# A change to a kernel

A Trainium2 kernel in Tile for eight cores. Each change is traced through the code before it is run; then its result is given, and at the end why.

## The inputs

From the reference program:

~~~python
kernel_name = 'mk_adaln_d1_jaxref_r4_683526'
~~~

The reference program's inputs, by name, type and shape, before any split over the cores:

~~~text
L0_attn_hidden_states: bfloat16 [8, 512, 256]
L0_attn_Wq: bfloat16 [256, 256]
L0_attn_Wk_down: bfloat16 [64, 256]
L0_attn_Wv_down: bfloat16 [64, 256]
L0_attn_q_to_latent: bfloat16 [16, 16, 64]
L0_attn_v_up: bfloat16 [16, 64, 16]
L0_attn_Wout: bfloat16 [256, 256]
L0_ffn_gate_w: bfloat16 [16, 256]
L0_ffn_up_w: bfloat16 [16, 1024, 256]
L0_ffn_up_b: bfloat16 [16, 1024]
L0_ffn_gw: bfloat16 [16, 1024, 256]
L0_ffn_gb: bfloat16 [16, 1024]
L0_ffn_down_w: bfloat16 [16, 256, 1024]
L0_ffn_down_b: bfloat16 [16, 256]
L0_ffn_sh_gate_w: bfloat16 [512, 256]
L0_ffn_sh_up_w: bfloat16 [512, 256]
L0_ffn_sh_down_w: bfloat16 [256, 512]
L0_c: bfloat16 [8, 256]
L0_wmod: bfloat16 [256, 1536]
~~~

## The kernel

This version passes the check below.

~~~python
from contextlib import ExitStack
import numpy as np
from concourse import mybir
import concourse.bass as bass
from concourse.libnrt import CoreAddress, get_dma_mask_from_physical, logical_to_physical_core_id
AF = mybir.ActivationFunctionType
ALU = mybir.AluOpType
AX = mybir.AxisListType
BF = mybir.dt.bfloat16
F16 = mybir.dt.float16
F32 = mybir.dt.float32
I32 = mybir.dt.int32
G8 = [list(range(8))]
NP = 4
LIMIT = 55.0
GRID = [-90.0, -17.0, -8.0, -4.0, -2.0, -1.0, 0.0, 0.25, 0.5, 0.75, 1.0, 1.25, 1.5, 2.0, 4.0, 8.0, 17.5]
def input_shard_spec():
    c = ("core_a", "core_b", "hbm")
    return {
        "L0_attn_hidden_states": (c, None, None),
        "L0_c": (c, None),
        "L0_ffn_up_w": (c, None, None),
        "L0_ffn_up_b": (c, None),
        "L0_ffn_gw": (c, None, None),
        "L0_ffn_gb": (c, None),
        "L0_ffn_down_w": (c, None, None),
        "L0_ffn_down_b": (c, None),
    }
def _pack(cols, dt):
    off, parts, o = {}, [], 0
    for n, a in cols.items():
        off[n] = (o, a.shape[1])
        o += a.shape[1]
        parts.append(a)
    return np.ascontiguousarray(np.concatenate(parts, 1)).astype(dt), off
def _consts():
    p = np.arange(128)
    c, e, k = p // 32, (p // 16) % 2, p % 16
    e2, b2 = p // 64, p % 64
    early = {
    }
    early["hms"] = 0.125 * ((p // 16)[:, None] == np.arange(8)[None])
    early["hm"] = ((p // 16)[:, None] == np.arange(32)[None]).astype(float)
    h = {}
    h["comb"] = ((e[:, None] == e[None]) & (k[:, None] == k[None])).astype(float)
    h["combh"] = -0.5 * h["comb"]
    h["esum"] = ((e[:, None] == e[None]) & (c[:, None] == 0)).astype(float)
    h["tri"] = ((e2[:, None] == e2[None]) & (b2[:, None] < b2[None])).astype(float)
    h["blk1"] = (e2[:, None] == e2[None]).astype(float)
    h["iota"] = np.tile(np.arange(512.0)[None], (128, 1))
    h["sid"] = np.repeat((p[:, None] + 128 * np.arange(4)[None]), 64, axis=1).astype(float)
    s4 = np.zeros((128, 32))
    for r in range(4):
        s4[r] = (np.arange(32) // 16) == (r % 2)
    h["sel4"] = s4
    h["blkb"] = (64.0 * b2)[:, None]
    f = {}
    f["pick"] = ((c[:, None] == 0) & (k[:, None] == 0) & (e[:, None] == e2[None])).astype(float)
    hh = np.arange(16)
    f["selq"] = (p[:, None] == 32 * (hh // 8) + hh % 8).astype(float)
    f["selk"] = (p[:, None] == 64 + 32 * (hh // 8) + hh % 8).astype(float)
    g = np.array(GRID)
    w = g[1:] - g[:-1]
    dlo = np.concatenate([[g[0]], g[1:16] - g[:15]])
    dst = np.concatenate([[w[0]], w[1:] - w[:-1]])
    f["tab"] = np.stack([dlo[k], dst[k]], 1)
    f["thr0"] = g[k][:, None]
    f["kv"] = (k / 16.0)[:, None]
    f["stepv"] = np.tile(np.array([1.0 / 16**n for n in range(1, NP)])[None], (128, 1))
    return _pack(early, np.float32), _pack(h, np.float16), _pack(f, np.float32)
def kernel(tc, ins, outs):
    nc = tc.nc
    V, S, P, T = nc.vector, nc.scalar, nc.gpsimd, nc.tensor
    I = {k.replace("L0_attn_", "").replace("L0_ffn_", "").replace("L0_", ""): v for k, v in ins.items()}
    out = outs[0]
    (etab, eoff), (htab, hoff), (ftab, foff) = _consts()
    edram = nc.inline_tensor(etab)
    hdr = nc.inline_tensor(htab)
    fdr = nc.inline_tensor(ftab)
    pid = nc.gpsimd.partition_id()
    with (
        tc.sbuf_pool(name="w", bufs=1) as W,
        tc.sbuf_pool(name="wk", bufs=2) as K2,
        tc.sbuf_pool(name="ex", bufs=5) as EX,
        tc.sbuf_pool(name="sl", bufs=1) as K1,
        tc.sbuf_pool(name="gx", bufs=8) as GX,
        tc.psum_pool(name="sm", bufs=2) as PA,
        tc.psum_pool(name="cx", bufs=2) as PC,
        tc.tile_pool(name="dr", bufs=1, space=bass.MemoryType.DRAM) as DR,
        ExitStack() as late,
    ):
        early = ExitStack()
        PB = early.enter_context(tc.psum_pool(name="big", bufs=2))
        def big(dt=F32):
            return PB.tile([128, 2, 512], F32, name="big")
        def tp():
            return PA.tile([128, 1024], BF, name="tp", tag="sm")
        def acc(shape, name="acc"):
            return PA.tile(shape, F32, name=name, tag="sm")
        npair = [0]
        def pair():
            npair[0] += 1
            if npair[0] % 3:
                return bank()[:], bank()[:]
            a0 = PC.tile([128, 512], F32, name="cxa", tag="cx")
            a1 = PC.tile([128, 512], F32, name="cxb", tag="cx")
            return a0[:], a1[:]
        cT = W.tile([128, 2], BF, name="cT")
        mhalf = W.tile([128, 4], F32, name="mhalf")
        V.memset(mhalf[:], -0.5)
        S.activation(W.tile([1, 1], F32, name="warm")[:], mhalf[0:1, 0:1], AF.Exp)
        x = W.tile([128, 4, 256], BF, name="x")
        wmA = W.tile([128, 2, 512], BF, name="wmA")
        wmB = W.tile([128, 2, 1024], BF, name="wmB")
        wqT = W.tile([128, 2, 256], BF, name="wqT")
        wkn = W.tile([64, 256], BF, name="wkn")
        wvn = W.tile([64, 256], BF, name="wvn")
        ql = W.tile([128, 2, 64], BF, name="ql")
        vu = W.tile([64, 16, 16], BF, name="vu")
        woT = W.tile([128, 2, 256], BF, name="woT")
        won = W.tile([128, 2, 256], BF, name="won")
        xT = W.tile([128, 2, 512], BF, name="xT")
        gwb = W.tile([128, 2, 16], BF, name="gwb")
        gw2n = W.tile([2, 256], BF, name="gw2n")
        biT = W.tile([128, 2, 16], BF, name="biT")
        ctE = W.tile([128, etab.shape[1]], F32, name="ctE")
        ctH = W.tile([128, htab.shape[1]], F16, name="ctH")
        ctF = W.tile([128, ftab.shape[1]], F32, name="ctF")
        hs = I["hidden_states"][0].rearrange("(a p) d -> p a d", p=128)
        wmd = I["wmod"].rearrange("(k p) j -> p k j", p=128)
        nc.sync.dma_start(out=x[:], in_=hs)
        with nc.allow_non_contiguous_dma(reason="256 elements"):
            nc.scalar.dma_start(out=cT[:], in_=I["c"].rearrange("o (k p) -> p (o k)", p=128))
        nc.scalar.dma_start(out=wmA[:], in_=wmd[:, :, 0:512])
        nc.sync.dma_start(out=ql[:], in_=I["q_to_latent"].rearrange("h d l -> (h d) l").rearrange("(k p) l -> p k l", p=128))
        nc.sync.dma_start(out=wkn[:], in_=I["Wk_down"][:, :])
        nc.sync.dma_start_transpose(wqT[:], I["Wq"][:, :])
        nc.gpsimd.dma_start(out=vu[:], in_=I["v_up"].rearrange("h l d -> l h d"))
        nc.sync.dma_start(out=ctE[:], in_=edram[:])
        nc.sync.dma_start(out=wvn[:], in_=I["Wv_down"][:, :])
        nc.sync.dma_start(out=wmB[:], in_=wmd[:, :, 512:1536])
        nc.sync.dma_start_transpose(woT[:], I["Wout"][:, :])
        nc.sync.dma_start_transpose(gwb[:], I["gate_w"][:, :])
        nc.sync.dma_start(out=won[:], in_=I["Wout"].rearrange("(k p) h -> p k h", p=128))
        nc.sync.dma_start_transpose(xT[:], I["hidden_states"][0])
        def cf(n):
            if n in eoff:
                o, wd = eoff[n]
                return ctE[:, o:o + wd]
            o, wd = foff[n]
            return ctF[:, o:o + wd]
        def ch(n):
            o, wd = hoff[n]
            return ctH[:, o:o + wd]
        upT = [W.tile([128, 2, 1024], BF, name=f"upT{e}") for e in range(2)]
        gnT = [W.tile([128, 2, 1024], BF, name=f"gnT{e}") for e in range(2)]
        dnT = [W.tile([128, 8, 256], BF, name=f"dnT{e}") for e in range(2)]
        sgT = W.tile([128, 2, 512], BF, name="sgT")
        suT = W.tile([128, 2, 512], BF, name="suT")
        sdT = W.tile([128, 4, 256], BF, name="sdT")
        nc.sync.dma_start(out=ctF[:], in_=fdr[:])
        nc.sync.dma_start(out=ctH[:], in_=hdr[:])
        nc.sync.dma_start_transpose(sgT[:], I["sh_gate_w"][:, :])
        nc.sync.dma_start_transpose(suT[:], I["sh_up_w"][:, :])
        nc.sync.dma_start_transpose(sdT[:], I["sh_down_w"][:, :])
        nc.sync.dma_start_transpose(biT[:, 0:1, :], I["up_b"].rearrange("e (f p) -> (e f) p", p=128))
        nc.sync.dma_start_transpose(biT[:, 1:2, :], I["gb"].rearrange("e (f p) -> (e f) p", p=128))
        for e in range(2):
            nc.sync.dma_start_transpose(gnT[e][:], I["gw"][e])
            nc.sync.dma_start_transpose(upT[e][:], I["up_w"][e])
            nc.sync.dma_start_transpose(dnT[e][:], I["down_w"][e])
        dbB = W.tile([128, 512], BF, name="dbB")
        nc.sync.dma_start(out=dbB[:], in_=I["down_b"].rearrange("(o e) d -> o (e d)", o=1).to_broadcast([128, 512]))
        dd = DR.tile([4096, 256], BF, name="dd")
        idb = W.tile([128, 128], BF, name="idb")
        idf = W.tile([128, 128], F32, name="idf")
        P.memset(idb[:], 0.0)
        P.affine_select(out=idb[:], in_=idb[:], pattern=[[-1, 128]], compare_op=ALU.not_equal, fill=1.0, base=0, channel_multiplier=1)
        P.tensor_copy(idf[:], idb[:])
        onef = W.tile([128, 128], F32, name="onef")
        P.memset(onef[:], 1.0)
        cf32 = W.tile([128, 2], F32, name="cf32")
        V.tensor_copy(cf32[:], cT[:])
        ce = W.tile([128, 2], F32, name="ce")
        S.activation(ce[:], cf32[:], AF.Exp, scale=-1.0)
        V.tensor_scalar(ce[:], ce[:], 1.0, None, op0=ALU.add)
        V.reciprocal(ce[:], ce[:])
        scf = W.tile([128, 2], F32, name="scf")
        V.tensor_tensor(scf[:], cf32[:], ce[:], op=ALU.mult)
        scT = W.tile([128, 2, 2], BF, name="scT")
        V.tensor_copy(scT[:, :, 0], scf[:])
        V.tensor_tensor(scT[:, :, 1], scf[:], scT[:, :, 0], op=ALU.subtract)
        mod = W.tile([128, 12], F32, name="mod")
        modp = W.tile([128, 12], F32, name="modp")
        def modcols(lo, n, src):
            pm = acc([128, 12, 2])
            for j in range(n):
                for k in range(2):
                    T.matmul(pm[:, j, :], lhsT=src[:, k, j * 128:(j + 1) * 128], rhs=scT[:, k, :], start=(k == 0), stop=(k == 1))
            V.reduce_sum(mod[:, lo:lo + n], pm[:, 0:n, :], axis=AX.X)
            V.tensor_scalar(modp[:, lo:lo + n], mod[:, lo:lo + n], 1.0, None, op0=ALU.add)
        modcols(0, 4, wmA)
        def guard4(dst, src, half):
            V.tensor_scalar(half, src, 0.0, 0.5, op0=ALU.is_ge, op1=ALU.subtract)
            V.tensor_tensor(dst, src, half, op=ALU.mult)
            V.scalar_tensor_tensor(dst, dst, 0.125, half, op0=ALU.max, op1=ALU.mult)
        gaG = W.tile([128, 256], F32, name="gaG")
        sbB = W.tile([128, 256], F32, name="sbB")
        cbB = W.tile([128, 256], F32, name="cbB")
        gbG = W.tile([128, 256], F32, name="gbG")
        gb4 = W.tile([128, 256], F32, name="gb4")
        gbs = W.tile([128, 256], F32, name="gbs")
        scB = W.tile([128, 2, 2, 128], BF, name="scB")
        def row(lo, dst):
            pb_ = acc([128, 256])
            for i in range(4):
                T.matmul(pb_[:], lhsT=scB[:, i // 2, i % 2, :], rhs=wmB[:, i // 2, lo:lo + 256], start=(i == 0), stop=(i == 3))
            if dst is cbB:
                S.activation(dst[:], pb_[:], AF.Copy, bias=1.0)
            elif dst is sbB:
                S.copy(dst[:], pb_[:])
            else:
                gbt = K2.tile([128, 256], F32, name="gbt")
                guard4(dst[:], pb_[:], gbt[:])
        def late_gb():
            if True:
                gbt = K2.tile([128, 256], F32, name="gbt")
                P.tensor_scalar(gbt[:], gbs[:], 0.0, 0.5, op0=ALU.is_ge, op1=ALU.subtract)
                P.tensor_tensor(gbs[:], gbs[:], gbt[:], op=ALU.mult)
                P.tensor_scalar(gbs[:], gbs[:], 0.125, None, op0=ALU.max)
                P.tensor_tensor(gbG[:], gbs[:], gbt[:], op=ALU.mult)
        def late_cols():
            modcols(4, 6, wmB[:, :, 0:768])
            V.tensor_copy(scB[:], scT[:].unsqueeze(3).to_broadcast([128, 2, 2, 128]))
        def late_ga():
            row(0, gaG)
            V.scalar_tensor_tensor(wog[:], woT[:], 4.0, gaG[:].unsqueeze(1).to_broadcast([128, 2, 256]), op0=ALU.mult, op1=ALU.mult)
        def late_b():
            row(256, sbB)
            row(512, cbB)
        def late_sdg():
            P.tensor_scalar(gb4[:], gbG[:], 4.0, None, op0=ALU.mult)
            for f in range(4):
                P.tensor_tensor(sdg[:, f, :], sdT[:, f, :], gb4[:], op=ALU.mult)
        def transposed(dst, blocks, eng=None):
            t_ = tp()
            o = 0
            for b in blocks:
                rows, w_ = b.shape[0], b.shape[1]
                T.transpose(t_[0:w_, o:o + rows], b, idb[0:rows, 0:rows])
                o += rows
            n = blocks[0].shape[1]
            src = t_[0:n, 0:o]
            if eng is S:
                S.copy(dst, src)
            else:
                V.tensor_copy(dst, src)
        qlT = W.tile([64, 256], BF, name="qlT")
        wkf = W.tile([128, 2, 256], BF, name="wkf")
        wvf = W.tile([128, 2, 256], BF, name="wvf")
        transposed(qlT[:], [ql[:, k, :] for k in range(2)], S)
        for wn, rhs, dst in ((wkn, qlT[:], wkf), (wvn, vu[:].rearrange("p h d -> p (h d)"), wvf)):
            pf = big()[:, 0, :].rearrange("p (k n) -> p k n", k=2)
            for k in range(2):
                T.matmul(pf[:, k, :], lhsT=wn[:, k * 128:(k + 1) * 128], rhs=rhs, start=True, stop=True)
            S.copy(dst[:], pf)
        def ln_stats(src, n, mv, rs):
            for a in range(n):
                st = K2.tile([128, 6], F32, name="st")
                V.bn_stats(st[:], src(a))
                V.bn_aggr(mv[:, a, :], st[:])
            V.tensor_scalar(rs, mv[:, 0:n, 1], 1e-5, None, op0=ALU.add)
            P.tensor_tensor(rs, rs, mhalf[:, 0:n], op=ALU.pow)
        mv1 = W.tile([128, 4, 2], F32, name="mv1")
        rs1 = W.tile([128, 4], F32, name="rs1")
        ln_stats(lambda a: x[:, a, :], 4, mv1, rs1[:])
        xn = W.tile([128, 4, 256], BF, name="xn")
        for a in range(4):
            V.tensor_scalar(xn[:, a, :], x[:, a, :], mv1[:, a, 0:1], rs1[:, a:a + 1], op0=ALU.subtract, op1=ALU.mult)
        hT = W.tile([128, 2, 512], BF, name="hT")
        tph = tp()
        for k in range(2):
            for a in range(4):
                T.transpose(tph[:, k * 512 + a * 128:k * 512 + (a + 1) * 128], xn[:, a, k * 128:(k + 1) * 128], idb[:])
        V.tensor_scalar(hT[:, 0, :], tph[:, 0:512], modp[:, 2:3], mod[:, 0:1], op0=ALU.mult, op1=ALU.add)
        S.activation(hT[:, 1, :], tph[:, 512:1024], AF.Identity, scale=modp[:, 3:4], bias=mod[:, 1:2])
        QT = W.tile([128, 2, 512], BF, name="QT")
        KT = W.tile([128, 2, 512], BF, name="KT")
        def proj(wt, oc, ps_):
            for k in range(2):
                T.matmul(ps_[:], lhsT=wt[:, k, oc * 128:(oc + 1) * 128], rhs=hT[:, k, :], start=(k == 0), stop=(k == 1))
            return ps_[:]
        def cxt():
            return PC.tile([128, 512], F32, name="cxp", tag="cx")
        S.copy(QT[:, 0, :], proj(wqT, 0, cxt()))
        S.copy(KT[:, 0, :], proj(wkf, 0, cxt()))
        Qm = W.tile([128, 2, 8, 512], BF, name="Qm", tag="qa")
        lastmask, lastmm = [], []
        def mask_q(oc, h):
            lastmask[:] = [V.tensor_scalar(Qm[:, oc, h, :], QT[:, oc, :], cf("hms")[:, h:h + 1], None, op0=ALU.mult).ins]
        mask_q(0, 0)
        mask_q(0, 1)
        mask_q(0, 2)
        mask_q(0, 3)
        Va = W.tile([128, 4, 16, 17], BF, name="Va")
        vam = P.memset(Va[:, :, :, 16:17], 1.0)
        with tc.issue_after(vam.ins):
            zt = W.tile([128, 512], BF, name="zt")
            P.memset(zt[:], 0.0)
            for i in range(4):
                nc.sync.dma_start(out=dd[i * 1024:(i + 1) * 1024, :].rearrange("(p b a) d -> p b (a d)", p=128, b=4), in_=zt[:].unsqueeze(1).to_broadcast([128, 4, 512]))
            nc.gpsimd.dma_start(out=gw2n[:], in_=I["gate_w"][bass.ds(pid * 2, 2), :])
        wog = W.tile([128, 2, 256], BF, name="wog")
        sdg = W.tile([128, 4, 256], BF, name="sdg")
        gw2T = W.tile([128, 2, 2], BF, name="gw2T")
        bif = W.tile([128, 2, 16], F32, name="bif")
        gwm = W.tile([128, 2, 16], F32, name="gwm")
        gws = W.tile([128, 2, 16], F32, name="gws")
        GH = W.tile([128, 2, 16], F32, name="GH")
        gwc = W.tile([128, 2, 16], F32, name="gwc")
        gwx = W.tile([128, 2, 2, 16], BF, name="gwx")
        gac = W.tile([128, 2], F32, name="gac")
        gah = W.tile([128, 2], F32, name="gah")
        gg = W.tile([128, 2, 16], F32, name="gg")
        ggx = W.tile([128, 2, 2, 16], BF, name="ggx")
        w2x = W.tile([128, 2, 2, 16], BF, name="w2x")
        def late_small():
            for k in range(2):
                V.tensor_scalar(gwm[:, k, :], gwb[:, k, :], modp[:, 8 + k:9 + k], None, op0=ALU.mult)
                V.tensor_scalar(gws[:, k, :], gwb[:, k, :], mod[:, 6 + k:7 + k], None, op0=ALU.mult)
            yield
            pgh = acc([128, 2, 16])
            for i, g_ in enumerate((gwm, gws)):
                for k in range(2):
                    T.matmul(pgh[:, i, :], lhsT=onef[:], rhs=g_[:, k, :], start=(k == 0), stop=(k == 1))
            V.tensor_copy(GH[:], pgh[:])
            V.scalar_tensor_tensor(gwc[:], GH[:, 0, :].unsqueeze(1).to_broadcast([128, 2, 16]), -1.0 / 256, gwm[:], op0=ALU.mult, op1=ALU.add)
            V.tensor_copy(gwx[:, 0], gwc[:])
            V.tensor_tensor(gwx[:, 1], gwc[:], gwx[:, 0], op=ALU.subtract)
        def late_w2():
            guard4(gac[:], mod[:, 4:6], gah[:])
            for k in range(2):
                V.tensor_scalar(gg[:, k, :], gwc[:, k, :], gac[:, k:k + 1], 4.0, op0=ALU.mult, op1=ALU.mult)
            V.tensor_copy(ggx[:, 0], gg[:])
            V.tensor_tensor(ggx[:, 1], gg[:], ggx[:, 0], op=ALU.subtract)
            yield
            pw = acc([128, 2, 16])
            for oc in range(2):
                for i in range(4):
                    T.matmul(pw[:, oc, :], lhsT=won[:, i // 2, oc * 128:(oc + 1) * 128], rhs=ggx[:, i % 2, i // 2, :], start=(i == 0), stop=(i == 3))
            V.tensor_copy(w2x[:, 0], pw[:])
            V.tensor_tensor(w2x[:, 1], pw[:], w2x[:, 0], op=ALU.subtract)
        def late_bias():
            V.tensor_copy(bif[:], biT[:])
            transposed(gw2T[:].rearrange("p a b -> p (a b)"), [gw2n[:, k * 128:(k + 1) * 128] for k in range(2)])
        flag = W.tile([1, 1], I32, name="flag")
        E_ = mybir.EngineType
        slow = []
        def logit_bound():
            hm = W.tile([128, 32], BF, name="hm")
            V.tensor_copy(hm[:], cf("hm"))
            sq = W.tile([128, 4, 512], BF, name="sq", tag="act")
            for i in range(4):
                src = (QT, KT)[i // 2][:, i % 2, :]
                V.tensor_tensor(sq[:, i, :], src, src, op=ALU.mult)
            yield
            pn = acc([128, 512])
            for i in range(4):
                T.matmul(pn[32 * i:32 * i + 32, :], lhsT=hm[:], rhs=sq[:, i, :], start=True, stop=True, tile_position=(0, 32 * i))
            nrm = W.tile([128, 1], F32, name="nrm")
            V.reduce_max(nrm[:], pn[:], axis=AX.X)
            yield
            pnn = acc([16, 2])
            T.matmul(pnn[:, 0:1], lhsT=cf("selq"), rhs=nrm[:], start=True, stop=True)
            T.matmul(pnn[:, 1:2], lhsT=cf("selk"), rhs=nrm[:], start=True, stop=True)
            nq = W.tile([16, 2], F32, name="nq")
            V.tensor_copy(nq[:], pnn[:])
            over = W.tile([16, 1], F32, name="over")
            V.tensor_tensor(over[:], nq[:, 0:1], nq[:, 1:2], op=ALU.mult)
            V.tensor_scalar(over[:], over[:], 64.0 * LIMIT * LIMIT, None, op0=ALU.is_gt)
            yield
            pf_ = acc([1, 1])
            T.matmul(pf_[:], lhsT=onef[0:16, 0:1], rhs=over[:], start=True, stop=True)
            with nc.allow_low_precision(reason="a count of at most 16"):
                V.reduce_sum(flag[:], pf_[:], axis=AX.X)
        def behind(fn):
            def go():
                with tc.issue_after(lastmm[0]), tc.issue_after(lastmask[0]):
                    fn()
            return go
        def v_proj():
            for i in range(4):
                if i % 2 == 0:
                    pv = cxt()
                for k in range(2):
                    T.matmul(pv[:, (i % 2) * 256:(i % 2 + 1) * 256], lhsT=hT[:, k, i * 128:(i + 1) * 128], rhs=wvf[:, k, :], start=(k == 0), stop=(k == 1))
                if i % 2:
                    V.tensor_copy(Va[:, i - 1:i + 1, :, 0:16], pv[:].rearrange("p (i h d) -> p i h d", i=2, h=16))
            for h in range(4, 8):
                mask_q(0, h)
        def second_half():
            V.tensor_copy(QT[:, 1, :], proj(wqT, 1, acc([128, 512])))
            S.copy(KT[:, 1, :], proj(wkf, 1, acc([128, 512])))
            for h in range(8):
                mask_q(1, h)
        lb, sm, w2 = logit_bound(), late_small(), late_w2()
        def step(gen):
            return behind(lambda: next(gen, None))
        fill = [behind(v_proj), behind(second_half), behind(late_cols), behind(late_ga), step(sm), behind(late_b), step(sm), step(w2),
                None, step(w2), step(lb), None, step(lb), step(lb), step(lb)]
        x2 = W.tile([128, 4, 256], F32, name="x2")
        h2T = W.tile([128, 2, 512], BF, name="h2T")
        h2n = W.tile([128, 4, 256], BF, name="h2n")
        zz = W.tile([16, 2, 512], BF, name="zz")
        mv2 = W.tile([128, 4, 2], F32, name="mv2")
        rs2 = W.tile([128, 4], F32, name="rs2")
        def modulated(j):
            tm = K2.tile([128, 256], F32, name="tm")
            V.scalar_tensor_tensor(tm[:], x2[:, j, :], mv2[:, j, 0:1], cbB[:], op0=ALU.subtract, op1=ALU.mult)
            V.scalar_tensor_tensor(h2n[:, j, :], tm[:], rs2[:, j:j + 1], sbB[:], op0=ALU.mult, op1=ALU.add)
        cls_pool, lastexp = [], []
        NOSYNC = mybir.DependencyInfo(mybir.DependencyClass.NoSync, mybir.DependencyReason.DATA)
        units = []
        for j in (3, 0, 1, 2):
            nh = min(8 // (j + 1), 8)
            us = [(oc, h0, nh) for oc in range(2) for h0 in range(0, 8, nh)]
            units += [(j, u, n == len(us) - 1) for n, u in enumerate(us)]
        def logits(j, u):
            oc, h0, nh = u
            pb = big()[:].rearrange("p b n -> p (b n)")
            for i in range(j + 1):
                step = min(nh, 4)
                for h in range(0, nh, step):
                    o = (i * nh + h) * 128
                    lastmm[:] = [T.matmul(pb[:, o:o + step * 128], lhsT=KT[:, oc, i * 128:(i + 1) * 128],
                             rhs=Qm[:, oc, h0 + h:h0 + h + step, j * 128:(j + 1) * 128], start=True, stop=True).ins]
            wd = nh * (j + 1) * 128
            eT = EX.tile([128, 1024], BF, name="eT", tag="eT")
            lastexp[:] = [S.activation(eT[:, 0:wd], pb[:, 0:wd], AF.Exp).ins]
            dg = eT[:, j * nh * 128:wd].rearrange("p (h t) -> p h t", h=nh)
            af = P.affine_select(out=dg, in_=dg, pattern=[[0, nh], [1, 128]], compare_op=ALU.is_ge,
                                 fill=0.0, base=0, channel_multiplier=-1)
            cls_pool[:] = [af.ins]
            return eT
        def ctx(bank):
            return bank[:, 0:272].rearrange("p (h d) -> p h d", h=16)
        def context(j, u, eT, pc):
            oc, h0, nh = u
            for hh in range(nh):
                h = 8 * oc + h0 + hh
                for i in range(j + 1):
                    o = (i * nh + hh) * 128
                    T.matmul(pc[:, h, :], lhsT=eT[:, o:o + 128], rhs=Va[:, i, h, :], start=(i == 0), stop=(i == j))
        def post_stages(j, bank):
            pc = ctx(bank)
            ts = slice(j * 128, (j + 1) * 128)
            rec = K2.tile([128, 16], F32, name="rec")
            V.reciprocal(rec[:], pc[:, :, 16])
            hd = K2.tile([128, 16, 16], BF, name="hd")
            V.tensor_tensor(hd[:], pc[:, :, 0:16], rec[:].unsqueeze(2).to_broadcast([128, 16, 16]), op=ALU.mult)
            yield
            hdT = K2.tile([128, 2, 128], BF, name="hdT")
            hv = hd[:].rearrange("p h d -> p (h d)")
            transposed(hdT[:].rearrange("p a b -> p (a b)"), [hv[:, oc * 128:(oc + 1) * 128] for oc in range(2)])
            yield
            pa = big()[:, 0, :] if j == 2 else acc([128, 512], "pa")
            pb_ = big()[:, 0, :] if j == 2 else pa
            po, pz, pzt = pa[:, 0:256], pb_[:, 256:272], pb_[0:16, 272:400]
            for oc in range(2):
                T.matmul(po, lhsT=hdT[:, oc, :], rhs=wog[:, oc, :], start=(oc == 0), stop=(oc == 1))
            for i in range(4):
                T.matmul(pz, lhsT=xT[:, i // 2, ts], rhs=gwx[:, i % 2, i // 2, :], start=(i == 0), stop=False)
            for i in range(4):
                T.matmul(pz, lhsT=hdT[:, i // 2, :], rhs=w2x[:, i % 2, i // 2, :], start=False, stop=(i == 3))
            V.tensor_tensor(x2[:, j, :], po, x[:, j, :], op=ALU.add)
            ln_stats(lambda a: x2[:, j, :], 1, mv2[:, j:j + 1], rs2[:, j:j + 1])
            zt_ = K2.tile([128, 16], F32, name="ztok")
            V.scalar_tensor_tensor(zt_[:], pz, rs2[:, j:j + 1], GH[:, 1, :], op0=ALU.mult, op1=ALU.add)
            V.tensor_scalar(zt_[:], zt_[:], 17.0, -90.0, op0=ALU.min, op1=ALU.max)
            yield
            T.transpose(pzt, zt_[:], idf[:])
            V.tensor_copy(zz[:, 0, ts], pzt)
            V.tensor_tensor(zz[:, 1, ts], pzt, zz[:, 0, ts], op=ALU.subtract)
        def post(j, bank):
            for _ in post_stages(j, bank):
                pass
        AHEAD = 3
        pend, pcs, donej, active = [], {}, [], []
        def drain_one():
            j, u, last, eT = pend.pop(0)
            if j not in pcs:
                pcs[j] = PC.tile([128, 512], F32, name="pcx", tag="cx")
            context(j, u, eT, ctx(pcs[j]))
            if last:
                donej.append(j)
        for n, (j, u, last) in enumerate(units):
            if n == 16:
                with tc.high_priority():
                    slow.append(nc.values_load(flag[0:1, 0:1], engines=(E_.Pool, E_.Activation, E_.PE, E_.DVE), min_val=0, max_val=16))
            eT = logits(j, u)
            pend.append((j, u, last, eT))
            if len(pend) > AHEAD:
                drain_one()
            if fill:
                f_ = fill.pop(0)
                if f_:
                    f_()
            for g_ in list(active):
                with tc.issue_after(lastmm[0]):
                    if next(g_, 0) == 0:
                        active.remove(g_)
            if donej:
                jj = donej.pop(0)
                active.append(post_stages(jj, pcs[jj]))
                next(active[-1])
        for g_ in active:
            for _ in g_:
                pass
        while pend:
            drain_one()
        while fill:
            fill.pop(0)()
        while donej:
            jj = donej.pop(0)
            post(jj, pcs[jj])
        act = W.tile([128, 4, 512], BF, name="act_s", tag="act")
        with tc.issue_after(lastexp[0]):
            pgb = big()[:, 0, 0:256]
            for i in range(4):
                T.matmul(pgb, lhsT=scB[:, i // 2, i % 2, :], rhs=wmB[:, i // 2, 768:1024], start=(i == 0), stop=(i == 3))
            S.copy(gbs[:], pgb)
        def shared_f(hf, f, eng, banks=None):
            cs = slice(hf * 256, hf * 256 + 256)
            pg_, pu_ = banks or pair()
            for k in range(2):
                T.matmul(pg_[:, 0:256], lhsT=sgT[:, k, f * 128:(f + 1) * 128], rhs=h2T[:, k, cs], start=(k == 0), stop=(k == 1))
            for k in range(2):
                T.matmul(pu_[:, 0:256], lhsT=suT[:, k, f * 128:(f + 1) * 128], rhs=h2T[:, k, cs], start=(k == 0), stop=(k == 1))
            sg = K2.tile([128, 256], BF, name="sgs")
            S.activation(sg[:], pg_[:, 0:256], AF.Silu)
            if eng is P:
                us = K2.tile([128, 256], BF, name="us")
                S.copy(us[:], pu_[:, 0:256])
                P.tensor_tensor(act[:, f, cs], us[:], sg[:], op=ALU.mult)
            else:
                V.tensor_tensor(act[:, f, cs], pu_[:, 0:256], sg[:], op=ALU.mult)
        def slow_attention():
            for j in range(4):
                pc = PC.tile([128, 512], F32, name="pcx", tag="cx")
                n = (j + 1) * 128
                nh = min(8 // (j + 1), 8)
                nb = nh // 2
                for oc in range(2):
                    for h0 in range(0, 8, nh):
                        pb = big()
                        for hh in range(nh):
                            T.matmul(pb[:, hh // nb, (hh % nb) * n:(hh % nb + 1) * n], lhsT=Qm[:, oc, h0 + hh, j * 128:n], rhs=KT[:, oc, 0:n], start=True, stop=True)
                        ls = K1.tile([128, 2, 512], F32, name="ls")
                        S.activation(ls[:, :, 0:nb * n], pb[:, :, 0:nb * n], AF.Copy, scale=-1.0)
                        lv = ls[:, :, 0:nb * n].rearrange("p b (h k) -> p b h k", h=nb)
                        dv = lv[:, :, :, j * 128:n]
                        P.affine_select(out=dv, in_=dv, pattern=[[0, 2], [0, nb], [-1, 128]], compare_op=ALU.is_ge, fill=1e30, base=0, channel_multiplier=1)
                        nm = K2.tile([128, 8], F32, name="nm")
                        V.tensor_reduce(nm[:, 0:nh].rearrange("p (b h) -> p b h", b=2), lv, axis=AX.X, op=ALU.min)
                        en = K1.tile([128, 2, 512], BF, name="en")
                        for hh in range(nh):
                            hs_ = slice((hh % nb) * n, (hh % nb + 1) * n)
                            S.activation(en[:, hh // nb, hs_], ls[:, hh // nb, hs_], AF.Exp, scale=-1.0, bias=nm[:, hh:hh + 1])
                        t_ = tp()
                        for hh in range(nh):
                            for i in range(j + 1):
                                o = (hh * (j + 1) + i) * 128
                                c0 = (hh % nb) * n + i * 128
                                T.transpose(t_[:, o:o + 128], en[:, hh // nb, c0:c0 + 128], idb[:])
                        et = K1.tile([128, 1024], BF, name="et")
                        V.tensor_copy(et[:, 0:nh * n], t_[:, 0:nh * n])
                        for hh in range(nh):
                            h = 8 * oc + h0 + hh
                            for i in range(j + 1):
                                o = (hh * (j + 1) + i) * 128
                                T.matmul(ctx(pc)[:, h, :], lhsT=et[:, o:o + 128], rhs=Va[:, i, h, :], start=(i == 0), stop=(i == j))
                post(j, pc)
        with tc.If(slow[0] > 0):
            slow_attention()
        early.close()
        PS = late.enter_context(tc.psum_pool(name="bank", bufs=4))
        def bank():
            return PS.tile([128, 512], F32, name="bank")
        for j in range(4):
            modulated(j)
        warm2 = S.activation(W.tile([1, 1], F32, name="warm2")[:], h2n[0:1, 0, 0:1], AF.Silu)
        zr = W.tile([4, 8, 512], BF, name="zr")
        zb = [W.tile([128, 64], BF, name=f"zb{v}") for v in range(2)]
        hdram = DR.tile([4096, 256], BF, name="hdram")
        with tc.issue_after(cls_pool[-1]):
            P.memset(zr[:, 0, 0:1], 0.0)
        with tc.collective(replica_groups=G8, shared_outs=[zr[:], zb[0][:], zb[1][:], hdram[:]], sems=4) as cc:
            s0, s1, s3, s2 = cc.sems
            i0 = cc.remote_dma_broadcast_einops(zr[:], zz[:], remote_sem=s0, rearrange="R (S e) v t -> S (v e) R t")
            i1 = cc.remote_dma_broadcast_einops(zb[0][:], zz[:, 0, :], remote_sem=s1, rearrange="R (S e) (i j) -> S (e R i) j", sizes={"i": 8})
            i3 = cc.remote_dma_broadcast_einops(zb[1][:], zz[:, 1, :], remote_sem=s3, rearrange="R (S e) (i j) -> S (e R i) j", sizes={"i": 8})
            i2 = cc.remote_dma_broadcast_einops(hdram[:].rearrange("(r a p) d -> r a p d", r=8, a=4), h2n[:], remote_sem=s2, repeat="R p a d -> S R a p d")
            with tc.issue_after(cc.triggers[-1].ins):
                late_gb()
                late_sdg()
            cc.wait_inc(s0, i0, acquire=[zr[:]])
            cc.wait_inc(s1, i1, acquire=[zb[0][:]])
            cc.wait_inc(s3, i3, acquire=[zb[1][:]])
            cc.wait_inc(s2, i2, acquire=[hdram[:]])
        sel4 = W.tile([4, 32], BF, name="sel4")
        with tc.issue_after(cls_pool[-1]):
            P.tensor_copy(sel4[:], ch("sel4")[0:4, :])
        ps = [bank() for _ in range(2)]
        for hf in range(2):
            for c in range(4):
                psi = T.matmul(ps[hf][32 * c:32 * c + 32, :], lhsT=sel4[:], rhs=zr[:, 2 * c + hf, :], start=True, stop=True, tile_position=(0, 32 * c))
        thr = W.tile([128, NP + 1], F32, name="thr")
        lo = W.tile([128, NP + 1], F32, name="lo")
        stp = W.tile([128, NP + 1], F32, name="stp")
        base = W.tile([128, NP + 1], F32, name="base")
        tcur = cf("thr0")
        j1 = W.tile([128, 512], BF, name="j1")
        j2 = W.tile([128, 512], BF, name="j2")
        fbs = (bank(), bank())
        tsh = PC.tile([128, 2, 512], BF, name="tsh", tag="cx")
        cxs = [PC.tile([128, 512], F32, name="cxs", tag="cx") for _ in range(2)]
        for n in range(NP):
            cnt = K2.tile([128, 2], F16, name="cnt")
            V.tensor_scalar(j1[:], ps[0][:], tcur, None, op0=ALU.is_ge, op1=ALU.add, accum_out=cnt[:, 0:1])
            with nc.allow_low_precision(reason="sums of 512 signs are exact in fp16"):
                sgi = S.activation(j2[:], ps[1][:], AF.Sign, bias=tcur, scale=-1.0, accum_out=cnt[:, 1:2])
            if n == 0:
                tc.add_manual_dep(sgi.ins, warm2.ins.name, NOSYNC, reason="the function table is loaded first")
                with tc.issue_after(psi.ins), tc.issue_after(sgi.ins):
                    for j in range(4):
                        for k in range(2):
                            T.transpose(tsh[:, k, j * 128:(j + 1) * 128], h2n[:, j, k * 128:(k + 1) * 128], idb[:])
                    for hf in range(2):
                        S.copy(h2T[:, :, hf * 256:hf * 256 + 256], tsh[:, :, hf * 256:hf * 256 + 256])
            pt = acc([128, 2])
            T.matmul(pt[:, 0:1], lhsT=ch("comb"), rhs=cnt[:, 0:1], start=True, stop=False)
            T.matmul(pt[:, 0:1], lhsT=ch("combh"), rhs=cnt[:, 1:2], start=False, stop=True)
            wv = K2.tile([128, 2], F16, name="wv")
            pj = acc([128, 2])
            if n == 0:
                V.scalar_tensor_tensor(wv[:], pt[:, 0:1].to_broadcast([128, 2]), -512.0, cf("tab"), op0=ALU.is_ge, op1=ALU.mult)
                esm = T.matmul(pj[:], lhsT=ch("esum"), rhs=wv[:], start=True, stop=True)
                V.tensor_copy(lo[:, 0:1], pj[:, 0:1])
                V.tensor_copy(stp[:, 0:1], pj[:, 1:2])
                V.scalar_tensor_tensor(thr[:, 1:2], stp[:, 0:1], cf("kv"), lo[:, 0:1], op0=ALU.mult, op1=ALU.add)
                V.tensor_scalar(stp[:, 1:NP], cf("stepv"), stp[:, 0:1], None, op0=ALU.mult)
                V.tensor_tensor(base[:, 0:1], lo[:, 0:1], stp[:, 1:2], op=ALU.subtract)
                V.scalar_tensor_tensor(base[:, 1:2], stp[:, 1:2], cf("kv"), base[:, 0:1], op0=ALU.mult, op1=ALU.add)
            else:
                wvi = V.tensor_scalar(wv[:, 0:1], pt[:, 0:1], -512.0, None, op0=ALU.is_ge)
                esm = T.matmul(pj[:, 0:1], lhsT=ch("esum"), rhs=wv[:, 0:1], start=True, stop=True)
                if n < NP - 1:
                    V.scalar_tensor_tensor(thr[:, n + 1:n + 2], pj[:, 0:1], stp[:, n:n + 1], base[:, 1:2], op0=ALU.mult, op1=ALU.add)
                V.scalar_tensor_tensor(lo[:, n:n + 1], pj[:, 0:1], stp[:, n:n + 1], base[:, 0:1], op0=ALU.mult, op1=ALU.add)
                if n < NP - 1:
                    V.tensor_tensor(base[:, 0:1], lo[:, n:n + 1], stp[:, n + 1:n + 2], op=ALU.subtract)
                    V.scalar_tensor_tensor(base[:, 1:2], stp[:, n + 1:n + 2], cf("kv"), base[:, 0:1], op0=ALU.mult, op1=ALU.add)
            tcur = thr[:, n + 1:n + 2]
            with tc.issue_after(esm.ins), tc.issue_after(sgi.ins):
                shared_f(0, n, P, (fbs, cxs)[n % 2])
        ed = W.tile([128, 2], F32, name="ed")
        V.tensor_copy(ed[:, 0:1], lo[:, NP - 1:NP])
        V.tensor_tensor(ed[:, 1:2], lo[:, NP - 1:NP], stp[:, NP - 1:NP], op=ALU.add)
        pe = acc([128, 2])
        T.matmul(pe[:], lhsT=cf("pick"), rhs=ed[:], start=True, stop=True)
        tlh = W.tile([128, 2], F32, name="tlh")
        tlhc = V.tensor_copy(tlh[:], pe[:])
        zs = W.tile([128, 64], F32, name="zs")
        V.tensor_tensor(zs[:], zb[0][:], zb[1][:], op=ALU.add)
        m1 = W.tile([128, 64], BF, name="m1")
        m2 = W.tile([128, 64], BF, name="m2")
        tot = W.tile([128, 2], F16, name="tot")
        V.tensor_scalar(m1[:], zs[:], tlh[:, 1:2], None, op0=ALU.is_ge, op1=ALU.add, accum_out=tot[:, 0:1])
        V.tensor_scalar(m2[:], zs[:], tlh[:, 0:1], None, op0=ALU.is_ge, op1=ALU.add, accum_out=tot[:, 1:2])
        pof = acc([128, 4])
        T.matmul(pof[:, 0:2], lhsT=ch("tri"), rhs=tot[:], start=True, stop=True)
        pofi = T.matmul(pof[:, 2:4], lhsT=ch("blk1"), rhs=tot[:], start=True, stop=True)
        with tc.issue_after(pofi.ins):
            shared_f(1, 0, P, fbs)
            shared_f(1, 1, P, cxs)
        of = W.tile([128, 4], F32, name="of")
        V.tensor_copy(of[:], pof[:])
        need = W.tile([128, 1], F32, name="need")
        V.tensor_scalar(need[:], of[:, 2:3], -1.0, 512.0, op0=ALU.mult, op1=ALU.add)
        c1 = W.tile([128, 64], F32, name="c1")
        c2 = W.tile([128, 64], F32, name="c2")
        zero64 = W.tile([128, 64], BF, name="zero64")
        V.memset(zero64[:], 0.0)
        V.tensor_tensor_scan(c1[:], m1[:], zero64[:], of[:, 0:1], op0=ALU.add, op1=ALU.add)
        V.tensor_tensor_scan(c2[:], m2[:], zero64[:], of[:, 1:2], op0=ALU.add, op1=ALU.add)
        V.tensor_tensor(c2[:], c2[:], c1[:], op=ALU.subtract)
        pay = W.tile([128, 2, 66], F16, name="pay")
        with tc.issue_after(tlhc.ins):
            V.memset(pay[:], 0.0)
            V.tensor_copy(pay[:, 0, 64:65], ch("blkb"))
            V.tensor_scalar(pay[:, 1, 64:65], ch("blkb"), -1.0, None, op0=ALU.mult)
        V.scalar_tensor_tensor(pay[:, 0, 0:64], c2[:], need[:], c1[:], op0=ALU.min, op1=ALU.add)
        cex = W.tile([128, 2], F32, name="cex")
        V.tensor_tensor(cex[:, 0:1], of[:, 1:2], of[:, 0:1], op=ALU.subtract)
        V.scalar_tensor_tensor(cex[:, 0:1], cex[:, 0:1], need[:], of[:, 0:1], op0=ALU.min, op1=ALU.add)
        V.tensor_copy(cex[:, 1:2], pay[:, 0, 63:64])
        V.tensor_scalar(pay[:, 1, 0:64], pay[:, 0, 0:64], -1.0, None, op0=ALU.mult)
        oh = W.tile([128, 2, 512], F16, name="oh")
        for i in range(2):
            V.tensor_scalar(oh[:, i, :], ch("iota"), cex[:, i:i + 1], None, op0=ALU.is_ge)
        idx = [W.tile([128, 4], I32, name=f"idx{e}") for e in range(2)]
        for e in range(2):
            pg = acc([128, 4, 66])
            for q in range(4):
                for i in range(2):
                    pgi = T.matmul(pg[:, q, :], lhsT=oh[64 * e:64 * e + 64, i, q * 128:(q + 1) * 128], rhs=pay[64 * e:64 * e + 64, i, :], start=(i == 0), stop=(i == 1))
            le = K2.tile([128, 4, 64], BF, name="le")
            V.tensor_tensor(le[:], pg[:, :, 0:64], ch("sid").rearrange("p (q j) -> p q j", q=4), op=ALU.is_le)
            ct = K2.tile([128, 4], F32, name="ct")
            V.reduce_sum(ct[:], le[:], axis=AX.X)
            idi = V.tensor_tensor(idx[e][:], ct[:], pg[:, :, 64], op=ALU.add)
        IOA = bass.IndirectOffsetOnAxis
        U32 = mybir.dt.uint32
        xgs = []
        gathers = []
        for e in range(2):
            for q in range(4):
                xg = GX.tile([128, 256], BF, name="xg")
                gi = P.indirect_dma_start(out=xg[:], out_offset=None, in_=hdram[:], in_offset=IOA(ap=idx[e][:, q:q + 1].bitcast(U32), axis=0))
                xgs.append(xg)
                gathers.append(gi.ins)
        bs = W.tile([128, 4, 256], F32, name="bs")
        with tc.issue_after(pgi.ins), tc.issue_after(sgi.ins), tc.issue_after(idi.ins):
            late_bias()
            for f in range(2, 4):
                shared_f(1, f, V)
            for a in range(4):
                pd = acc([128, 256])
                for f in range(4):
                    T.matmul(pd[:], lhsT=act[:, f, a * 128:(a + 1) * 128], rhs=sdg[:, f, :], start=(f == 0), stop=(f == 3))
                V.tensor_tensor(bs[:, a, :], pd[:], x2[:, a, :], op=ALU.add)
        xgT = [W.tile([128, 2, 512], BF, name=f"xgT{e}") for e in range(2)]
        sc = [W.tile([128, 4], F32, name=f"sc{e}") for e in range(2)]
        acb = W.tile([128, 2, 8, 512], BF, name="acb", tag="qa")
        ac = [acb[:, e] for e in range(2)]
        dsc = [EX.tile([128, 4, 256], BF, name=f"dsc{e}", tag="eT") for e in range(2)]
        def gather_T(e, q):
            xg = xgs[4 * e + q]
            t_ = tp()
            for k in range(2):
                T.transpose(t_[:, k * 128:(k + 1) * 128], xg[:, k * 128:(k + 1) * 128], idb[:])
            V.tensor_copy(xgT[e][:, :, q * 128:(q + 1) * 128], t_[:, 0:256].rearrange("p (k t) -> p k t", k=2))
        def gather_score(e):
            psc = acc([128, 4])
            for q in range(4):
                for k in range(2):
                    T.matmul(psc[:, q:q + 1], lhsT=xgT[e][:, k, q * 128:(q + 1) * 128], rhs=gw2T[:, k, e:e + 1], start=(k == 0), stop=(k == 1))
            S.activation(sc[e][:], psc[:], AF.Tanh, scale=0.5)
            V.tensor_scalar(sc[e][:], sc[e][:], 0.5, 0.5, op0=ALU.mult, op1=ALU.add)
        def scaled_bias(e, q):
            S.activation(dsc[e][:, q, :], dbB[:, e * 256:(e + 1) * 256], AF.Copy, scale=sc[e][:, q:q + 1])
        def gate_up_mm(e, f, pg_, pu_, cs):
            for w_, p_ in ((gnT, pg_), (upT, pu_)):
                for k in range(2):
                    T.matmul(p_[:, cs], lhsT=w_[e][:, k, f * 128:(f + 1) * 128], rhs=xgT[e][:, k, cs], start=(k == 0), stop=(k == 1))
        def gate_up(e, f, begun=None):
            if True:
                pg_, pu_ = begun or pair()
                if not begun:
                    gate_up_mm(e, f, pg_, pu_, slice(0, 512))
                sg = K2.tile([128, 512], BF, name="sg")
                S.activation(sg[:], pg_, AF.Silu, bias=bif[:, 1, e * 8 + f:e * 8 + f + 1])
                V.scalar_tensor_tensor(ac[e][:, f, :], pu_, bif[:, 0, e * 8 + f:e * 8 + f + 1], sg[:], op0=ALU.add, op1=ALU.mult)
        done0 = [[], []]
        def down(e, q):
            sc_prev = done0[e]
            if True:
                pd = acc([128, 256])
                for f in range(8):
                    T.matmul(pd[:], lhsT=ac[e][:, f, q * 128:(q + 1) * 128], rhs=dnT[e][:, f, :], start=(f == 0), stop=(f == 7))
                eo = EX.tile([128, 256], BF, name="eo")
                V.scalar_tensor_tensor(eo[:], pd[:], sc[e][:, q:q + 1], dsc[e][:, q, :], op0=ALU.mult, op1=ALU.add)
                sct = P.indirect_dma_start(out=dd[:], out_offset=IOA(ap=idx[e][:, q:q + 1].bitcast(U32), axis=0), in_=eo[:], in_offset=None,
                                           compute_op=ALU.add, oob_is_err=True)
                for p_ in sc_prev:
                    tc.declare_no_dep(sct.ins, p_, reason="distinct rows")
                for p_ in done0[0] if e else ():
                    tc.add_manual_dep(sct.ins, p_.name, mybir.DependencyInfo(mybir.DependencyClass.Sync, mybir.DependencyReason.DATA), reason="adds to the same rows")
                sc_prev.append(sct.ins)
        first = {}
        for q in range(4):
            gather_T(0, q)
            for f in range(3):
                if q == 0:
                    first[f] = pair()
                gate_up_mm(0, f, *first[f], slice(q * 128, q * 128 + 128))
        for f in range(8):
            gate_up(0, f, first.get(f))
            if f == 1:
                gather_score(0)
            if f >= 2 and f < 6:
                gather_T(1, f - 2)
            if f >= 4:
                scaled_bias(0, f - 4)
        for f in range(8):
            gate_up(1, f)
            if f < 4:
                down(0, f)
            if f == 4:
                gather_score(1)
            if f >= 4:
                scaled_bias(1, f - 4)
        for q in range(4):
            down(1, q)
        ddv = dd[:].rearrange("(s a p) d -> s a p d", s=8, a=4)
        rc = [W.tile([128, 8, 256], BF, name=f"rc{a}") for a in range(4)]
        fin = [W.tile([128, 8, 256], BF, name=f"fin{a}") for a in range(4)]
        y = W.tile([128, 4, 256], BF, name="y")
        with tc.issue_after(gathers[-1]):
            for a in range(4):
                P.memset(fin[a][:], 0.0)
        with tc.collective(replica_groups=G8, shared_outs=[r[:] for r in rc + fin], sems=8) as cc:
            inc = [cc.remote_dma_broadcast_einops(rc[a][:], ddv[:, a], remote_sem=cc.sems[a], rearrange="R S p d -> S p R d") for a in range(4)]
            for trig in cc.triggers:
                for p_ in done0[1]:
                    tc.add_manual_dep(trig.ins, p_.name, mybir.DependencyInfo(mybir.DependencyClass.Sync, mybir.DependencyReason.DATA), reason="sends the summed rows")
            for a in range(4):
                cc.wait_inc(cc.sems[a], inc[a], acquire=[rc[a][:]])
            for a in range(4):
                pr = acc([128, 256])
                for r in range(8):
                    T.matmul(pr[:], lhsT=idb[:], rhs=rc[a][:, r, :], start=(r == 0), stop=(r == 7))
                tmp = K2.tile([128, 256], F32, name="tmp")
                V.scalar_tensor_tensor(tmp[:], pr[:], 4.0, gbG[:], op0=ALU.mult, op1=ALU.mult)
                V.tensor_tensor(y[:, a, :], tmp[:], bs[:, a, :], op=ALU.add)
            for a in range(4):
                for arm in tc.SwitchCoreId([mybir.EngineType.Pool]):
                    rank = arm.logical % 8
                    first_ = arm.logical - rank
                    dst = logical_to_physical_core_id(first_, arm.node_id_4)
                    to = CoreAddress.from_physical(dst)
                    mask = get_dma_mask_from_physical(int(arm) % 128, dst)
                    cc.remote_dma(fin[a][:, rank, :], y[:, a, :], remote_sem=cc.sems[4 + a], pid=to.pnc, routing_id=to.rid, dma_engine_mask=mask)
                    if rank == 0:
                        total = sum(get_dma_mask_from_physical(logical_to_physical_core_id(first_ + r, arm.node_id_4), dst).bit_count() for r in range(8))
                        cc.wait_inc(cc.sems[4 + a], total, acquire=[fin[a][:]])
        with tc.If(nc.sync.partition_id() == 0):
            for a in range(4):
                nc.sync.dma_start(out=out[:, a * 128:(a + 1) * 128, :].rearrange("b p d -> p b d"), in_=fin[a][:])
~~~

## The check

Each version is built for the chip and then run in the instruction-level simulator with its race detector on. The run must end, and the outputs must be finite and agree with the reference within bounds. A version can fail by a data race, a semaphore race, a deadlock, NaN or inf, wrong values, a read of memory that it has not written, or a refusal by the build. The simulator fills memory that was never written with NaN and refuses most reads of bytes that still belong to an earlier tile. Tile gives a tile its slot at its first write; tiles of one tag take their slots in the order in which the code first writes them, while other ready work may be reordered; a deadlock over slots is found when the kernel is built.

## Change 1, to the kernel above

~~~diff
--- before.py
+++ after.py
@@ -296,12 +296,10 @@
         S.copy(KT[:, 0, :], proj(wkf, 0, cxt()))
         Qm = W.tile([128, 2, 8, 512], BF, name="Qm", tag="qa")
         lastmask, lastmm = [], []
-        def mask_q(oc, h):
-            lastmask[:] = [V.tensor_scalar(Qm[:, oc, h, :], QT[:, oc, :], cf("hms")[:, h:h + 1], None, op0=ALU.mult).ins]
-        mask_q(0, 0)
-        mask_q(0, 1)
-        mask_q(0, 2)
-        mask_q(0, 3)
+        def mask_q(oc, lo, hi):
+            for h in range(8):
+                lastmask[:] = [V.tensor_scalar(Qm[:, oc, h, lo:hi], QT[:, oc, lo:hi], cf("hms")[:, h:h + 1], None, op0=ALU.mult).ins]
+        mask_q(0, 384, 512)
         Va = W.tile([128, 4, 16, 17], BF, name="Va")
         vam = P.memset(Va[:, :, :, 16:17], 1.0)
         with tc.issue_after(vam.ins):
@@ -396,17 +394,16 @@
                     T.matmul(pv[:, (i % 2) * 256:(i % 2 + 1) * 256], lhsT=hT[:, k, i * 128:(i + 1) * 128], rhs=wvf[:, k, :], start=(k == 0), stop=(k == 1))
                 if i % 2:
                     V.tensor_copy(Va[:, i - 1:i + 1, :, 0:16], pv[:].rearrange("p (i h d) -> p i h d", i=2, h=16))
-            for h in range(4, 8):
-                mask_q(0, h)
         def second_half():
             V.tensor_copy(QT[:, 1, :], proj(wqT, 1, acc([128, 512])))
             S.copy(KT[:, 1, :], proj(wkf, 1, acc([128, 512])))
-            for h in range(8):
-                mask_q(1, h)
+            mask_q(1, 384, 512)
         lb, sm, w2 = logit_bound(), late_small(), late_w2()
         def step(gen):
             return behind(lambda: next(gen, None))
-        fill = [behind(v_proj), behind(second_half), behind(late_cols), behind(late_ga), step(sm), behind(late_b), step(sm), step(w2),
+        def rest(oc):
+            return behind(lambda: mask_q(oc, 0, 384))
+        fill = [behind(v_proj), behind(second_half), behind(late_cols), rest(0), behind(late_ga), step(sm), rest(1), behind(late_b), step(sm), step(w2),
                 None, step(w2), step(lb), None, step(lb), step(lb), step(lb)]
         x2 = W.tile([128, 4, 256], F32, name="x2")
         h2T = W.tile([128, 2, 512], BF, name="h2T")
@@ -759,10 +756,11 @@
             V.tensor_scalar(sc[e][:], sc[e][:], 0.5, 0.5, op0=ALU.mult, op1=ALU.add)
         def scaled_bias(e, q):
             S.activation(dsc[e][:, q, :], dbB[:, e * 256:(e + 1) * 256], AF.Copy, scale=sc[e][:, q:q + 1])
+        gum = []
         def gate_up_mm(e, f, pg_, pu_, cs):
             for w_, p_ in ((gnT, pg_), (upT, pu_)):
                 for k in range(2):
-                    T.matmul(p_[:, cs], lhsT=w_[e][:, k, f * 128:(f + 1) * 128], rhs=xgT[e][:, k, cs], start=(k == 0), stop=(k == 1))
+                    gum[:] = [T.matmul(p_[:, cs], lhsT=w_[e][:, k, f * 128:(f + 1) * 128], rhs=xgT[e][:, k, cs], start=(k == 0), stop=(k == 1)).ins]
         def gate_up(e, f, begun=None):
             if True:
                 pg_, pu_ = begun or pair()
@@ -789,7 +787,8 @@
                 sc_prev.append(sct.ins)
         first = {}
         for q in range(4):
-            gather_T(0, q)
+            with tc.issue_after(gum[0]) if q else ExitStack():
+                gather_T(0, q)
             for f in range(3):
                 if q == 0:
                     first[f] = pair()
~~~

### Trace

**Step 1. The hunks in order.**
- Hunk 1: `mask_q(oc, lo, hi)` now writes all eight heads over columns `lo:hi` of `Qm[:, oc, h]`. The four early calls become `mask_q(0, 384, 512)`.
- Hunk 2: `v_proj` loses heads 4 to 7, and `second_half` masks only `384:512` of oc 1. A new `rest(oc)` masks `0:384`, and `fill` gains `rest(0)` and `rest(1)`. No tag, bank or shape changes.
- Hunk 3: `gum` holds the last matmul instruction of `gate_up_mm`.
- Hunk 4: `gather_T(0, q)` for q above 0 runs under `tc.issue_after(gum[0])`. It touches the `sm` transposes on TensorE and the vector copy into `xgT[0]`.

**Step 2. The unit table.**
`for j in (3, 0, 1, 2)` with `nh = min(8 // (j + 1), 8)` gives these units:
- j=3, nh=2: n=0..7, with oc 0 at 0..3 and oc 1 at 4..7.
- j=0, nh=8: n=8 and 9.
- j=1, nh=4: n=10..13.
- j=2, nh=2: n=14..21.

That is 22 trips. Each trip runs, in order: the `if n == 16` load, `logits`, a possible `drain_one`, one `fill.pop(0)`, the active post stages, then a new post stage.

**Step 3. Are all parts of `Qm` written before `logits` reads them?**
- n=0 reads `Qm[:, 0, 0:2, 384:512]`. The early `mask_q(0, 384, 512)` wrote all heads there.
- n=4 reads oc 1, heads 0 and 1, columns 384:512. `second_half` is fill entry 1, so it is traced at n=1, after `QT[:, 1, :]` is written in full.
- n=8 reads oc 0, all heads, columns 0:128. `rest(0)` is fill entry 3.
- n=9 reads the same of oc 1. `rest(1)` is entry 6.
- j=1 and j=2 use 128:384, also written by entries 3 and 6.

The two ranges 0:384 and 384:512 cover 512. No `Qm` column is missing.

**Step 4. Are the new mask operands legal?**
The input is `QT[:, oc, lo:hi]`, bf16 in SBUF. The scalar is `cf("hms")[:, h:h + 1]`, an fp32 `[128, 1]` operand. The output is a bf16 run starting at byte offset 0 or 768 of its head row. All start at partition 0. The VectorE page lets a scalar operand be read at its own dtype. The parameter `lo` is local, so the later tile `lo` is untouched. `behind` reads `lastmask[0]` before calling `fn`, and the early mask call has already filled that list. Nothing is wrong here.

**Step 5. Where do the other fill entries fall now?**
The old list had 8 + 7 = 15 entries, indices 0..14. The new first line has ten: 0 v_proj, 1 second_half, 2 late_cols, 3 rest(0), 4 late_ga, 5 sm, 6 rest(1), 7 late_b, 8 sm, 9 w2. The second line has seven: 10 None, 11 w2, 12 lb, 13 None, 14 lb, 15 lb, 16 lb. The total is 17, and every entry from `step(w2)` on moves two trips later.

**Step 6. Does the first `post_stages` still find its weights?**
`AHEAD = 3`, so unit 0 drains at n=3 and unit 7, the last of j=3, drains at n=10. Stage one runs at n=10. Stage two, the `hdT` transposes, runs at n=11. Stage three, at n=12, reads `wog`, `gwx`, `w2x` and `GH`.
- `wog` comes from entry 4.
- `gwx` and `GH` come from the second `sm` step, entry 8.
- `w2x` comes from the second `w2` step, entry 11, one trip before its read.

`late_ga` needs `scB` from entry 2. `late_w2` needs `gwc` (entry 8) at entry 9. These readers are still served, with `w2x` now the tightest.

**Step 7. Is `flag` written before `values_load`?**
`logit_bound` has three `yield` lines, so it takes four `next` calls to finish:
- first call, entry 12: `hm` and `sq`;
- second, entry 14: `pn` and `nrm`;
- third, entry 15: `pnn`, `nq` and `over`;
- fourth, entry 16: `pf_` and `V.reduce_sum(flag[:], pf_[:], axis=AX.X)`.

Entry 16 is popped at trip n=16. In that trip the code first meets `if n == 16:` and traces `nc.values_load(flag[0:1, 0:1], ...)`, then `logits`, then `drain_one`, and only then `f_ = fill.pop(0)`. So the load comes ahead of the sole write of `flag`.

In the passing version the fourth `lb` step was entry 14, popped at n=14, two trips before the load.

**Step 8. Can anything else put bytes in `flag`, or move the load behind the write?**
The only lines naming `flag` are `flag = W.tile([1, 1], I32, name="flag")`, the `reduce_sum` and the `values_load`. There is no memset. Dependencies are tracked from the traced accesses, so a read traced first gets no edge from a later write; the later `reduce_sum` becomes a write-after-read that follows the load. `tc.high_priority()` pulls the load earlier if anything. On every schedule the load therefore precedes the write.

A tile gets its slot at its first write, so at the load `flag` holds nothing of its own: either NaN-filled bytes or a tile without a slot. The four engines Pool, Activation, PE and DVE would load that word, and `tc.If(slow[0] > 0)` would branch on it. How the builder words a read of a tile with no slot is not in the printed lines. The fault itself is a read of never-written memory.

**Step 9. Does the `gum` ordering make a cycle?**
At q=0 the context is `ExitStack()`, and `gate_up_mm(0, f, ...)` fills `gum` for f=0..2. At q=1 the two transposes wait behind the f=2 matmul of q=0, which reads `xgT[0][:, k, 0:128]` from the q=0 copy. That matmul needs nothing from q=1, and q=2 and q=3 repeat the pattern. `gum[0]` is an `.ins`, as the other `issue_after` arguments are. `issue_after` adds edges only on TensorE, so the vector copy is not bound by it. The edges follow trace order and no ring closes.

**Step 10. Weighing.**
The mask split, the later `w2x` and the `gum` edges hold. The two extra `fill` entries push the fourth `step(lb)` from trip 14 to trip 16, behind the load at the top of that trip. That fault is certain on every schedule. The forecast is a read of `flag` before anything has written it. A less likely form is a build-time refusal or stall over the tile's missing slot.

Verdict before the run: it reads memory that it has not written, or goes out of bounds (chance of passing: 3 in 100).

### Result

The version read memory that it had not written, or went out of bounds.

~~~text
concourse.bass_interp.WorkerFailure: Worker process crashed during simulation: 1 (exit code 1), 2 (exit code 1), 3 (exit code 1), 4 (exit code 1), 5 (exit code 1), 6 (exit code 1), 7 (exit code 1), 8 (exit code 1)
Worker 1 raised RuntimeError: Attempt to read data for sbuf tensor flag_316 (id: 82) accessed memory that's uninitialized
(The other workers' errors are in this exception's `raised`, and on stderr.)
~~~

## Trying a fix

Step 7 already found this fault: `flag_316` is the SBUF tile `flag`, read by `values_load` at n=16 ahead of the fourth `step(lb)`, which sits at index 16. A repair can bring that step below 16; dropping both `None` entries does so and keeps `rest(0)` and `rest(1)` in place.

~~~diff
--- before.py
+++ after.py
@@ -405,5 +405,5 @@
             return behind(lambda: mask_q(oc, 0, 384))
         fill = [behind(v_proj), behind(second_half), behind(late_cols), rest(0), behind(late_ga), step(sm), rest(1), behind(late_b), step(sm), step(w2),
-                None, step(w2), step(lb), None, step(lb), step(lb), step(lb)]
+                step(w2), step(lb), step(lb), step(lb), step(lb)]
         x2 = W.tile([128, 4, 256], F32, name="x2")
         h2T = W.tile([128, 2, 512], BF, name="h2T")
~~~

The list now has 15 entries: the second `step(w2)` at 10, `step(lb)` at 11 to 14, so `flag` is written two trips before the load. `w2x` is ready before n=12. The three `lb` steps that take `sm` tiles fall on trips 12 to 14, as in the passing version, so slot pressure there is unchanged. What remains is a fault in the mask split or the `gum` edges that the early crash hid; both traced clean. Chance of passing: 88 in 100.

The patched version passed the check.

The run confirms that a fourth `step(lb)` at index 14 lets `flag` be written before the load, and the simulator then passes the whole version; the patched version was not run on a chip. The patch cures the fault and keeps the mask split and the `gum` edges. It gives up the two empty `fill` trips. Moving the `if n == 16:` load to a later trip was another place to mend. No run tested a hunk alone.

## Why change 1 failed

The rule that decides the case is that Tile derives dependencies from the accesses in the order in which they are traced, so a read traced ahead of the only write gets no edge from it. In the passing kernel no edge had to be added by hand: the index of the fourth `step(lb)` alone put the write two trips before the load.

A chip would be harmed too: by the code, `tc.If(slow[0] > 0)` would branch on a word the kernel had not yet computed, so the choice of `slow_attention()` would not follow the logit bound (not run).

The trace in hindsight. Step 7 decided it, with the order inside trip 16. Step 8's list of the lines that name `flag` holds against the printed code, and so does the count of entries in step 5. Step 8 left open how a read of a tile without a slot is reported; the result settles that the build went through and the simulator refused the read as uninitialized. The patched version keeps the mask split and the `gum` edges and passes, which agrees with steps 3 and 9 in the simulator.

To carry over. When entries are added to a list that is popped once per loop trip, recount the trip of every later entry and compare it with reads fixed to a trip number such as `if n == 16`, including the order within that trip.
